# Ordering the rewrite of the per-group attention bias buffer on the Scalar engine in a conv + adaLN transformer block

A Trainium2 kernel in raw Bass, reviewed for correctness before it was run.

## The reference

~~~python
import numpy as np
import jax
import jax.numpy as jnp
def _softmax(x, axis=-1):
    return jax.nn.softmax(x, axis=axis)
def _gelu(x):
    return jax.nn.gelu(x, approximate=True)
def _silu(x):
    return jax.nn.silu(x)
def _sigmoid(x):
    return jax.nn.sigmoid(x)
def _layernorm(x, axis=-1, eps=1e-05):
    m = jnp.mean(x, axis=axis, keepdims=True)
    v = jnp.var(x, axis=axis, keepdims=True)
    return (x - m) / jnp.sqrt(v + eps)
def _scatter_add(tgt, idx, src, axis=0):
    return tgt.at[idx].add(src)
def _segment_sum(src, seg, n):
    return jax.ops.segment_sum(src, seg, n)
kernel_name = 'mk_cond_resid_d2_seqx_r8_1a7272'
def setup_inputs(seed: int=0):
    np.random.seed(seed)
    _w = jnp.asarray
    def _rec_inputs():
        import jax
        import jax.numpy as jnp
        _rk = jax.random.key(seed)
        x = -0.000125 + 0.9999 * jax.random.normal(jax.random.fold_in(_rk, 1), (32, 32, 256), jnp.float32)
        _lenS = 32 - jax.random.randint(jax.random.fold_in(_rk, 7), (32,), 0, max(1, 32 // 4) + 1, jnp.int32)
        _lenS2 = 32 - jax.random.randint(jax.random.fold_in(_rk, 8), (32,), 0, max(1, 32 // 4) + 1, jnp.int32)
        cond_2048 = 0.000782532 + 0.100527 * jax.random.normal(jax.random.fold_in(_rk, 11), (32, 256), jnp.float32)
        return (x, cond_2048)
    x, cond_2048 = _rec_inputs()
    def _L0_cond_setup():
        import jax, jax.numpy as jnp
        import numpy as np
        key = jax.random.key(seed)
        k1, k2 = jax.random.split(key)
        B, T, C, K = (4, 512, 256, 4)
        x = jax.random.normal(k1, (B, T, C), dtype=jnp.float32)
        w = jax.random.normal(k2, (K, 1, C), dtype=jnp.float32) * 0.1
        return {'x': x, 'w': w}
    _L0_cond_all = _L0_cond_setup()
    _L0_cond_in = {k: v for k, v in _L0_cond_all.items() if k in ()}
    del _L0_cond_all
    def _L1_cond_setup():
        import jax, jax.numpy as jnp
        import numpy as np
        DIM = 256
        H = 16
        DH = 128
        INNER = H * DH
        MLP = 4 * DIM
        B, T = (2, 256)
        EPS = 1e-06
        def _ln(x):
            mu = jnp.mean(x, axis=-1, keepdims=True)
            var = jnp.var(x, axis=-1, keepdims=True)
            return (x - mu) * jax.lax.rsqrt(var + EPS)
        key = jax.random.key(seed)
        ks = jax.random.split(key, 12)
        s = 0.02
        return {'x': jax.random.normal(ks[0], (B, T, DIM), jnp.float32), 'timestep_embed': jax.random.normal(ks[1], (B, DIM), jnp.float32), 'ada_w': jax.random.normal(ks[2], (DIM, 6 * DIM), jnp.float32) * s, 'ada_b': jnp.zeros((6 * DIM,), jnp.float32), 'qkv_w': jax.random.normal(ks[3], (DIM, 3 * INNER), jnp.float32) * s, 'qkv_b': jnp.zeros((3 * INNER,), jnp.float32), 'out_w': jax.random.normal(ks[4], (INNER, DIM), jnp.float32) * s, 'out_b': jnp.zeros((DIM,), jnp.float32), 'ffn_w1': jax.random.normal(ks[5], (DIM, MLP), jnp.float32) * s, 'ffn_b1': jnp.zeros((MLP,), jnp.float32), 'ffn_w2': jax.random.normal(ks[6], (MLP, DIM), jnp.float32) * s, 'ffn_b2': jnp.zeros((DIM,), jnp.float32)}
    _L1_cond_all = _L1_cond_setup()
    _L1_cond_in = {k: v for k, v in _L1_cond_all.items() if k in ('ada_w', 'ada_b', 'qkv_w', 'qkv_b', 'out_w', 'out_b', 'ffn_w1', 'ffn_b1', 'ffn_w2', 'ffn_b2')}
    del _L1_cond_all
    return {'x': x, 'cond_2048': cond_2048, 'L1_cond_ada_w': _L1_cond_in['ada_w'], 'L1_cond_ada_b': _L1_cond_in['ada_b'], 'L1_cond_qkv_w': _L1_cond_in['qkv_w'], 'L1_cond_qkv_b': _L1_cond_in['qkv_b'], 'L1_cond_out_w': _L1_cond_in['out_w'], 'L1_cond_out_b': _L1_cond_in['out_b'], 'L1_cond_ffn_w1': _L1_cond_in['ffn_w1'], 'L1_cond_ffn_b1': _L1_cond_in['ffn_b1'], 'L1_cond_ffn_w2': _L1_cond_in['ffn_w2'], 'L1_cond_ffn_b2': _L1_cond_in['ffn_b2']}
def reference(x, cond_2048, L1_cond_ada_w, L1_cond_ada_b, L1_cond_qkv_w, L1_cond_qkv_b, L1_cond_out_w, L1_cond_out_b, L1_cond_ffn_w1, L1_cond_ffn_b1, L1_cond_ffn_w2, L1_cond_ffn_b2):
    import jax
    import jax.numpy as jnp
    def _L0_cond_ref(x, w):
        import jax, jax.numpy as jnp
        import numpy as np
        K = w.shape[0]
        C = x.shape[-1]
        y = jax.lax.conv_general_dilated(x, w, window_strides=(1,), padding=[(K - 1, 0)], dimension_numbers=('NHC', 'HIO', 'NHC'), feature_group_count=C)
        return y
    def _L1_cond_ref(x, timestep_embed, ada_w, ada_b, qkv_w, qkv_b, out_w, out_b, ffn_w1, ffn_b1, ffn_w2, ffn_b2):
        import jax, jax.numpy as jnp
        import numpy as np
        DIM = 256
        H = 16
        DH = 128
        INNER = H * DH
        MLP = 4 * DIM
        B, T = (2, 256)
        EPS = 1e-06
        def _ln(x):
            mu = jnp.mean(x, axis=-1, keepdims=True)
            var = jnp.var(x, axis=-1, keepdims=True)
            return (x - mu) * jax.lax.rsqrt(var + EPS)
        Bc, Tc, D = x.shape
        ada = (timestep_embed @ ada_w + ada_b)[:, None, :]
        shift1, scale1, gate1, shift2, scale2, gate2 = jnp.split(ada, 6, axis=-1)
        x1 = _ln(x) * (1.0 + scale1) + shift1
        qkv = (x1 @ qkv_w + qkv_b).reshape(Bc, Tc, 3, H, DH)
        q, k, v = (qkv[:, :, 0], qkv[:, :, 1], qkv[:, :, 2])
        scale = DH ** (-0.5)
        attn = jnp.einsum('bthd,bshd->bhts', q, k) * scale
        attn = jax.nn.softmax(attn, axis=-1)
        attn_out = jnp.einsum('bhts,bshd->bthd', attn, v).reshape(Bc, Tc, INNER)
        attn_out = attn_out @ out_w + out_b
        x = x + gate1 * attn_out
        x2 = _ln(x) * (1.0 + scale2) + shift2
        h = jax.nn.gelu(x2 @ ffn_w1 + ffn_b1, approximate=False)
        x = x + gate2 * (h @ ffn_w2 + ffn_b2)
        return x
    x = x + _L0_cond_ref(x, cond_2048[:, None, :])
    x = x + _L1_cond_ref(x, cond_2048, L1_cond_ada_w, L1_cond_ada_b, L1_cond_qkv_w, L1_cond_qkv_b, L1_cond_out_w, L1_cond_out_b, L1_cond_ffn_w1, L1_cond_ffn_b1, L1_cond_ffn_w2, L1_cond_ffn_b2)
    return x
_drawn_inputs = setup_inputs
def setup_inputs(seed=0):
    import zlib
    import numpy as np
    out = dict(_drawn_inputs(seed))
    spreads = {'L1_cond_ada_b': (0.0, 0.8),
     'L1_cond_qkv_b': (0.0, 0.8),
     'L1_cond_out_b': (0.0, 2.0),
     'L1_cond_ffn_b1': (0.0, 0.8),
     'L1_cond_ffn_b2': (0.0, 2.0)}
    factors = {'L1_cond_ada_w': 8.0,
     'L1_cond_qkv_w': 8.0,
     'L1_cond_out_w': 8.0,
     'L1_cond_ffn_w1': 8.0,
     'L1_cond_ffn_w2': 8.0}
    for name, (base, spread) in spreads.items():
        noise = np.random.default_rng([zlib.crc32(name.encode()), seed]).standard_normal(out[name].shape)
        drawn = base * np.exp(spread * noise) if base else spread * noise
        out[name] = jnp.asarray(drawn.astype(out[name].dtype))
    for name, factor in factors.items():
        out[name] = (out[name] * factor).astype(out[name].dtype)
    return out
~~~

## The kernel before

This version failed with a data race:

~~~text
RaceCondition: Single-core race (core 0)
WRITE(bg) without proper synchronization with prior op READ(bg) which is Activation instruction #114, but this WRITE is only synchronized with Activation instructions through #113.
Prior Instruction I-486 : ACT Activation wait:S[attn_out]>=R[Activation_tmp_483] out=[dt.float32r@oh_set+1024:[[2048, 128], [1, 512]]] in=[dt.float32@bank4_set:[[512, 128], [1, 512]], dt.float32@bg_set+10:[[12, 128], [1, 1]], 1, 0] func=ActivationFunctionType.Identity  update:S[attn_out_high]++1
Current Instruction I-495 : ACT Activation out=[dt.float32@bg_set+8:[[12, 128], [1, 4]]] in=[dt.float32@bT_set:R[Activation_tmp_493][[72, 128], [1, 4]], 0, 1, 0] func=ActivationFunctionType.Copy  update:S[group_biases_copied]++1
~~~

~~~python
from contextlib import ExitStack
import concourse.bass as bass
from concourse import mybir
F32 = mybir.dt.float32
F32R = mybir.dt.float32r
ALU = mybir.AluOpType
ACT = mybir.ActivationFunctionType
AX_X = mybir.AxisListType.X
P = 128
HALVES = 2
EPS = 1e-6
def cond_resid_block_kernel(nc, x, cond, ada_w, ada_b, qkv_w, qkv_b, out_w, out_b,
                            ffn_w1, ffn_b1, ffn_w2, ffn_b2, out):
    B, T, C = x.shape
    TOK = B * T
    CT = C // P
    INNER = out_w.shape[0]
    NH = INNER // P
    GH = 4
    NG = NH // GH
    HT = TOK // HALVES
    HB = B // HALVES
    TG = HT // P
    QB = P // T
    MLP = ffn_w1.shape[1]
    MT = MLP // P
    ADA = ada_w.shape[1] // P
    SCALE = float(P) ** -0.5
    PIECE = 512
    UNIT_BANKS = 2 * GH + TG
    assert T == 32 and HT == PIECE and GH * P == PIECE and CT == 2 and MT == 8
    B_QKV, B_ADA = 0, 3 * NH
    B_OUT = B_ADA + ADA
    B_F1 = B_OUT + CT
    B_F2 = B_F1 + MT
    NBIAS = B_F2 + CT
    SHIFT1, SCALE1, GATE1, SHIFT2, SCALE2, GATE2 = range(6)
    DVE_LAGS = list(range(1, 13))
    PE_LAGS = [0] + list(range(13, T))
    ND = len(PE_LAGS) * CT
    DVE_CONV_OPS = CT * (len(DVE_LAGS) + 1)
    with ExitStack() as ctx:
        def sb(name, shape, dt=F32):
            return ctx.enter_context(nc.sbuf_tensor(name, shape, dt))
        def sem(name):
            return ctx.enter_context(nc.semaphore(name))
        x0 = sb("x0", [P, CT, TOK])
        xc = sb("xc", [P, CT, TOK])
        x1h = sb("x1h", [P, CT, TOK], F32R)
        x1l = sb("x1l", [P, CT, TOK], F32R)
        yacc = sb("yacc", [P, CT, TOK])
        raw = sb("raw", [P, 8 * PIECE])
        wh = sb("wh", [P, 8 * PIECE], F32R)
        wl = sb("wl", [P, 8 * PIECE], F32R)
        pool = sb("pool", [P, 16 * PIECE])
        pt = sb("pt", [P, HALVES, TG, GH, P])
        oh = sb("oh", [P, GH, HT], F32R)
        ol = sb("ol", [P, GH, HT], F32R)
        sd = sb("sd", [P, PIECE])
        pe_ = sb("pexp", [P, PIECE])
        pn = sb("pnorm", [P, PIECE])
        hh = sb("hh", [P, MT, HT], F32R)
        hl = sb("hl", [P, MT, HT], F32R)
        adaw = sb("adaw", [P, CT, ada_w.shape[1]])
        ident = sb("ident", [P, P])
        ones = sb("ones", [P, P])
        rows = sb("rows", [NBIAS, P])
        crow = sb("crow", [B, C])
        bT = sb("bT", [P, NBIAS])
        condT = sb("condT", [P, CT, B])
        adaT = sb("adaT", [P, ADA, B])
        bg = sb("bg", [P, 3, GH])
        mx = sb("mx", [P, GH * TG])
        sm = sb("sm", [P, GH * TG])
        rc = sb("rc", [P, GH * TG])
        ve = sb("ve", [P, TG])
        rs = sb("rs", [P, TG])
        mhalf = sb("mhalf", [P, TG])
        q_sb = pool[:, 0:2048].rearrange("p (h t) -> p h t", h=GH)
        k_sb = pool[:, 2048:4096].rearrange("p (h t) -> p h t", h=GH)
        v_sb = pool[:, 4096:8192].rearrange("p (s g n) -> p s g n", s=HALVES, g=TG)
        diag = pool[:, 0:ND * P].rearrange("p (n c) -> p n c", c=P)
        xtok = pool[:, 6144:8192].rearrange("p (n c) -> p n c", c=C)
        hf = q_sb
        sq2 = k_sb
        otok = v_sb
        banks = [ctx.enter_context(nc.psum_tensor(f"bank{i}", [P, 512], F32)) for i in range(8)]
        PB, S_BANK, OB, YB = banks[0:3], banks[3], banks[4:6], banks[6:8]
        s_xin, s_row, s_adaw = sem("x_loaded"), sem("rows_loaded"), sem("adaw_loaded")
        s_xinb = sem("x_loaded_second")
        s_raw = [sem(f"raw_{n}_loaded") for n in ("q", "k", "v", "o")]
        s_const, s_id0, s_zero = sem("constants_set"), sem("ident_zeroed"), sem("pt_zeroed")
        s_bt, s_btc = sem("biases_transposed"), sem("biases_copied")
        s_bg = sem("group_biases_copied")
        s_xt, s_xe, s_xeb = sem("x_transposed"), sem("x_copied"), sem("x_copied_second")
        s_diag, s_cpe, s_cdve = sem("diagonals_built"), sem("conv_pe_done"), sem("conv_dve_steps")
        s_adap, s_adat = sem("ada_product"), sem("ada_steps")
        s_in, s_mean, s_xm, s_sq = sem("ln_input"), sem("ln_mean"), sem("ln_centred"), sem("ln_squares")
        s_var, s_ve, s_rs, s_rb = sem("ln_var"), sem("ln_var_eps"), sem("ln_rstd"), sem("ln_rstd_spread")
        s_mod, s_x1f, s_hi, s_lo = sem("ln_steps"), sem("x1_full"), sem("x1_high"), sem("x1_low")
        s_whi, s_wlo = sem("weights_high"), sem("weights_low")
        s_proj, s_ev = sem("projections"), sem("projections_copied")
        s_s, s_mx, s_sd, s_e = sem("scores"), sem("score_max"), sem("scores_less_max"), sem("exps")
        s_sum, s_rc, s_pn, s_pt = sem("exp_sums"), sem("sum_recips"), sem("probs"), sem("probs_transposed")
        s_pv, s_ohi, s_olo = sem("attn_out"), sem("attn_out_high"), sem("attn_out_low")
        s_y, s_ya = sem("out_proj"), sem("out_proj_added")
        s_res = sem("residual_steps")
        s_f1, s_hf, s_hhi, s_hlo = sem("ffn_hidden"), sem("gelu_done"), sem("hidden_high"), sem("hidden_low")
        s_f2, s_fin, s_ft, s_fe = sem("ffn_out"), sem("result_steps"), sem("result_transposed"), sem("result_copied")
        s_out = sem("stored")
        def half(t, ct, n):
            return t[:, ct, n * HT:(n + 1) * HT]
        def by_batch(ap):
            return ap.rearrange("p (b t) -> p b t", t=T)
        def ada(chunk, ct, n):
            v = adaT[:, CT * chunk + ct, n * HB:(n + 1) * HB]
            return v.unsqueeze(2).to_broadcast([P, HB, T])
        def ln_in(n, ct):
            return half(xc, ct, n) if n < 2 else half(yacc, ct, n - 2)
        def ln_c(n, ct):
            return half(yacc, ct, n) if n < 2 else half(x0, ct, n - 2)
        def ln_sq(n, ct):
            return half(x0, ct, n) if n < 2 else sq2[:, CT * (n - 2) + ct, :]
        LN_BANK = [YB[0], YB[0], PB[0], OB[0]]
        x_v = x.rearrange("(n q) t c -> (q t) n c", q=QB)
        out_v = out.rearrange("(n q) t c -> (q t) n c", q=QB)
        qkv_v = qkv_w.rearrange("(k p) n -> p k n", p=P)
        block = ctx.enter_context(nc.Block())
        @block.sync
        def _(sp):
            sp.dma_start(crow[:, :], cond).then_inc(s_row, 16)
            sp.dma_start(xtok[:, 0:TG, :], x_v[:, 0:TG, :]).then_inc(s_xin, 16)
            for at, src in ((B_QKV, qkv_b), (B_ADA, ada_b), (B_OUT, out_b), (B_F1, ffn_b1), (B_F2, ffn_b2)):
                n = src.shape[0] // P
                sp.dma_start(rows[at:at + n, :], src.rearrange("(n p) -> n p", p=P)).then_inc(s_row, 16)
            sp.dma_start(xtok[:, TG:2 * TG, :], x_v[:, TG:2 * TG, :]).then_inc(s_xinb, 16)
            sp.dma_start(adaw[:, :, :], ada_w.rearrange("(k p) n -> p k n", p=P)).then_inc(s_adaw, 16)
            def load_group(hg):
                for i in range(3):
                    if not isinstance(hg, int):
                        sp.wait_ge(s_wlo, hg * 8 - 8 + 2 * i + 2)
                    sp.dma_start(raw[:, 1024 * i:1024 * (i + 1)].rearrange("p (k n) -> p k n", k=CT),
                                 qkv_v[:, :, bass.ds(hg * PIECE + i * INNER, PIECE)]).then_inc(s_raw[i], 16)
                if not isinstance(hg, int):
                    sp.wait_ge(s_wlo, hg * 8)
                sp.dma_start(raw[:, 3072:4096].rearrange("p (h n) -> p h n", h=GH),
                             out_w[bass.ds(hg * PIECE, PIECE), :].rearrange("(h p) n -> p h n", p=P))\
                    .then_inc(s_raw[3], 16)
            load_group(0)
            with sp.Fori(1, NG) as hg:
                load_group(hg)
            w1_v = ffn_w1.rearrange("(k p) n -> p k n", p=P)
            w2_v = ffn_w2.rearrange("(k p) n -> p k n", p=P)
            for i in range(4):
                sp.wait_ge(s_wlo, 8 * (NG - 1) + 2 * i + 2)
                dst = raw[:, 1024 * i:1024 * (i + 1)]
                if i < 2:
                    sp.dma_start(dst, w1_v[:, i, :]).then_inc(s_raw[i], 16)
                else:
                    sp.dma_start(dst.rearrange("p (k n) -> p k n", k=4), w2_v[:, 4 * (i - 2):4 * (i - 1), :])\
                        .then_inc(s_raw[i], 16)
            for n in range(2 * HALVES):
                sp.wait_ge(s_fe, n + 1)
                sp.dma_start(out_v[:, 2 * n:2 * n + 2, :],
                             otok[:, 0, n, :].rearrange("p (m c) -> p m c", c=C)).then_inc(s_out, 16)
            sp.wait_ge(s_out, 16 * 2 * HALVES)
        @block.gpsimd
        def _(g):
            g.memset(ident[:, :], 0.0).then_inc(s_id0, 1)
            g.wait_ge(s_id0, 1)
            g.affine_select(out=ident[:, :], in_=ident[:, :], compare_op=ALU.not_equal, fill=1.0,
                            base=0, pattern=[[-1, P]], channel_multiplier=1).then_inc(s_const, 1)
            g.memset(ones[:, :], 1.0 / C).then_inc(s_const, 1)
            g.memset(mhalf[:, :], -0.5).then_inc(s_const, 1)
            g.wait_ge(s_const, 3)
            g.memset(pt[:, :, :, :, :], 0.0).then_inc(s_zero, 1)
            def low_parts(hg, pieces):
                for p in pieces:
                    cols = slice(PIECE * p, PIECE * (p + 1))
                    g.wait_ge(s_whi, hg * 8 + (p + 1))
                    g.tensor_tensor(wl[:, cols], raw[:, cols], wh[:, cols].bitcast(F32), ALU.subtract)\
                        .then_inc(s_wlo, 1)
            def rstd(n):
                g.wait_ge(s_ve, n + 1)
                g.tensor_tensor(rs[:, :], ve[:, :], mhalf[:, :], ALU.pow).then_inc(s_rs, 1)
            low_parts(0, range(0, 4))
            rstd(0)
            low_parts(0, range(4, 6))
            rstd(1)
            low_parts(0, range(6, 8))
            low_parts(1, range(0, 6))
            with g.Fori(1, NG) as hg:
                low_parts(hg, range(6, 8))
                low_parts(hg + 1, range(0, 6))
            rstd(2)
            low_parts(NG, range(6, 8))
            def hidden_low(n, m):
                g.wait_ge(s_hhi, MT * n + m + 1)
                g.tensor_tensor(hl[:, m, :], hf[:, m % 4, :], hh[:, m, :].bitcast(F32), ALU.subtract)\
                    .then_inc(s_hlo, 1)
            for m in range(4):
                hidden_low(0, m)
            rstd(3)
            for m in range(4, MT):
                hidden_low(0, m)
            for m in range(MT):
                hidden_low(1, m)
        @block.scalar
        def _(a):
            def high_parts(hg, pieces):
                first = isinstance(hg, int) and hg == 0
                for p in pieces:
                    cols = slice(PIECE * p, PIECE * (p + 1))
                    if p % 2 == 0:
                        a.wait_ge(s_raw[p // 2], hg * 16 + 16)
                        if not first:
                            if p < 6:
                                a.wait_ge(s_proj, hg * 24 - 8 + 4 * (p // 2))
                            else:
                                a.wait_ge(s_y, hg * 4)
                    a.activation(wh[:, cols], raw[:, cols], ACT.Copy).then_inc(s_whi, 1)
            a.wait_ge(s_bt, 1)
            a.activation(condT[:, :, :], S_BANK[:, 128:128 + CT * B].rearrange("p (k b) -> p k b", k=CT),
                         ACT.Copy).then_inc(s_btc, 1)
            a.wait_ge(s_const, 1)
            a.wait_ge(s_btc, 1)
            for n in range(ND):
                j, ct = PE_LAGS[n // CT], n % CT
                a.activation(diag[:, n, :], ident[:, :], ACT.Copy,
                             scale=condT[:, ct, T - 1 - j:T - j]).then_inc(s_diag, 1)
                if n in (7, 9):
                    cb = (n - 7) // 2
                    a.wait_ge(s_xt, 3 + cb)
                    a.activation(half(x0, cb, 1), YB[cb][:, :], ACT.Copy).then_inc(s_xeb, 1)
                if n == 11:
                    a.wait_ge(s_bt, 2)
                    a.activation(bT[:, :], PB[2][:, 0:NBIAS], ACT.Copy).then_inc(s_btc, 1)
            high_parts(0, range(0, 4))
            def squares(n):
                for ct in range(CT):
                    a.wait_ge(s_xm, CT * n + ct + 1)
                    a.activation(ln_sq(n, ct), ln_c(n, ct), ACT.Square).then_inc(s_sq, 1)
            def x1_high(n):
                for ct in range(CT):
                    a.wait_ge(s_x1f, CT * n + ct + 1)
                    a.activation(half(x1h, ct, n % 2), ln_c(n, ct), ACT.Copy).then_inc(s_hi, 1)
            squares(0)
            high_parts(0, range(4, 6))
            x1_high(0)
            def evac(hg, u, j):
                a.wait_ge(s_proj, hg * 24 + (12 * u + j + 1))
                src = PB[j % 3][:, :]
                if j < 2 * GH:
                    dst = (q_sb if j < GH else k_sb)[:, j % GH, :]
                    a.activation(dst, src, ACT.Identity, bias=bg[:, j // GH, j % GH:j % GH + 1])\
                        .then_inc(s_ev, 1)
                else:
                    a.activation(v_sb[:, u, j - 2 * GH, :], src, ACT.Copy).then_inc(s_ev, 1)
            def exps(hg, back, units):
                a.wait_ge(s_sd, hg * 2 + (units + 1))
                a.activation(pe_[:, :], sd[:, :], ACT.Exp, scale=SCALE).then_inc(s_e, 1)
            def o_high(hg, prev):
                for h in range(GH):
                    a.wait_ge(s_pv, hg * 8 + (4 * prev + h + 1))
                    a.activation(oh[:, h, :], OB[h % 2][:, :], ACT.Identity,
                                 bias=bg[:, 2, h:h + 1]).then_inc(s_ohi, 1)
            def group_biases(hg, part, width):
                src = bT[:, B_QKV:B_QKV + 3 * NH].rearrange("p (w g h) -> p w g h", w=3, g=NG)
                a.activation(bg[:, part:part + width, :], src[:, part:part + width, bass.ds(hg, 1), :]
                             .rearrange("p w g h -> p w (g h)"), ACT.Copy).then_inc(s_bg, 1)
            def body(hg, first):
                group_biases(hg, 0, 2)
                a.wait_ge(s_bg, hg * 2 + 1)
                for j in range(UNIT_BANKS):
                    evac(hg, 0, j)
                    if j == 1 and not first:
                        exps(hg, None, -1)
                    if first and j == 7:
                        squares(1)
                if first:
                    x1_high(1)
                if not first:
                    o_high(hg, -1)
                group_biases(hg, 2, 1)
                a.wait_ge(s_bg, hg * 2 + 2)
                for j in range(UNIT_BANKS):
                    evac(hg, 1, j)
                    if j == 1:
                        exps(hg, None, 0)
                    if j == 2:
                        high_parts(hg, range(6, 8))
                    if j == 5:
                        high_parts(hg + 1, range(0, 2))
                    if j == 9:
                        high_parts(hg + 1, range(2, 4))
                high_parts(hg + 1, range(4, 6))
                o_high(hg, 0)
            a.wait_ge(s_btc, 2)
            body(0, True)
            with a.Fori(1, NG) as hg:
                body(hg, False)
            exps(NG - 1, None, 1)
            o_high_last = NG - 1
            for h in range(GH):
                a.wait_ge(s_pv, o_high_last * 8 + 4 + h + 1)
                a.activation(oh[:, h, :], OB[h % 2][:, :], ACT.Identity,
                             bias=bg[:, 2, h:h + 1])\
                    .then_inc(s_ohi, 1)
                if h == 1:
                    squares(2)
            high_parts(NG, range(6, 8))
            x1_high(2)
            def hidden(n, m):
                a.wait_ge(s_f1, MT * n + m + 1)
                if MT * n + m >= 4:
                    a.wait_ge(s_hlo, MT * n + m - 3)
                a.activation(hf[:, m % 4, :], PB[m % 3][:, :], ACT.Gelu,
                             bias=bT[:, B_F1 + m:B_F1 + m + 1]).then_inc(s_hf, 1)
                a.wait_ge(s_hf, MT * n + m + 1)
                a.activation(hh[:, m, :], hf[:, m % 4, :], ACT.Copy).then_inc(s_hhi, 1)
            for m in range(MT):
                hidden(0, m)
                if m == 2:
                    squares(3)
            x1_high(3)
            for m in range(MT):
                hidden(1, m)
            for n in range(1, 2 * HALVES, 2):
                a.wait_ge(s_ft, n + 1)
                a.activation(otok[:, 0, n, :], OB[1][:, :], ACT.Copy).then_inc(s_fe, 1)
        @block.vector
        def _(v):
            for ct in range(CT):
                v.wait_ge(s_xt, ct + 1)
                v.tensor_copy(half(x0, ct, 0), OB[ct][:, :]).then_inc(s_xe, 1)
            def conv(n):
                base = n * DVE_CONV_OPS
                step = 0
                for j in DVE_LAGS:
                    for ct in range(CT):
                        xs = by_batch(half(x0, ct, n))
                        acc = by_batch(half(xc, ct, n))
                        w = condT[:, ct, T - 1 - j:T - j]
                        if j == 1:
                            v.scalar_tensor_tensor(out=acc[:, :, 1:], in0=xs[:, :, :T - 1], scalar=w,
                                                   in1=xs[:, :, 1:], op0=ALU.mult, op1=ALU.add).then_inc(s_cdve, 1)
                            v.tensor_copy(acc[:, :, 0:1], xs[:, :, 0:1]).then_inc(s_cdve, 1)
                            step += 2
                            continue
                        v.wait_ge(s_cdve, base + (step - 1 if j > 2 else 2 * (ct + 1)))
                        v.scalar_tensor_tensor(out=acc[:, :, j:], in0=xs[:, :, :T - j], scalar=w,
                                               in1=acc[:, :, j:], op0=ALU.mult, op1=ALU.add).then_inc(s_cdve, 1)
                        step += 1
                for ct in range(CT):
                    v.wait_ge(s_cdve, base + step)
                    v.wait_ge(s_cpe, CT * n + ct + 1)
                    src = (PB if n == 0 else OB)[ct][:, :]
                    v.tensor_tensor(half(xc, ct, n), half(xc, ct, n), src, ALU.add).then_inc(s_in, 1)
            def centre(n):
                v.wait_ge(s_mean, n + 1)
                v.wait_ge(s_in, CT * (n + 1))
                for ct in range(CT):
                    v.tensor_tensor(ln_c(n, ct), ln_in(n, ct), LN_BANK[n][:, :], ALU.subtract)\
                        .then_inc(s_xm, 1)
            def var_eps(n):
                v.wait_ge(s_var, n + 1)
                v.tensor_scalar(ve[:, :], LN_BANK[n][:, 0:TG], EPS, None, ALU.add).then_inc(s_ve, 1)
            def modulate(n):
                shift, scale = (SHIFT1, SCALE1) if n < 2 else (SHIFT2, SCALE2)
                hn = n % 2
                v.wait_ge(s_rb, n + 1)
                v.wait_ge(s_sq, CT * (n + 1))
                for ct in range(CT):
                    v.tensor_tensor(ln_c(n, ct), ln_c(n, ct), LN_BANK[n][:, :], ALU.mult).then_inc(s_mod, 1)
                for ct in range(CT):
                    v.wait_ge(s_mod, 4 * n + ct + 1)
                    c = by_batch(ln_c(n, ct))
                    v.tensor_tensor(c, c, ada(scale, ct, hn), ALU.mult).then_inc(s_mod, 1)
                for ct in range(CT):
                    v.wait_ge(s_mod, 4 * n + ct + 3)
                    c = by_batch(ln_c(n, ct))
                    v.tensor_tensor(c, c, ada(shift, ct, hn), ALU.add).then_inc(s_x1f, 1)
                for ct in range(CT):
                    v.wait_ge(s_hi, CT * n + ct + 1)
                    v.tensor_tensor(half(x1l, ct, hn), ln_c(n, ct), half(x1h, ct, hn).bitcast(F32),
                                    ALU.subtract).then_inc(s_lo, 1)
            v.wait_ge(s_btc, 1)
            v.wait_ge(s_xe, CT)
            conv(0)
            centre(0)
            v.wait_ge(s_adap, 1)
            v.wait_ge(s_btc, 2)
            v.tensor_tensor(adaT[:, :, :], PB[2][:, 0:ADA * B].rearrange("p (m b) -> p m b", b=B),
                            bT[:, B_ADA:B_ADA + ADA].unsqueeze(2).to_broadcast([P, ADA, B]),
                            ALU.add).then_inc(s_adat, 1)
            v.wait_ge(s_adat, 1)
            for chunk in (SCALE1, SCALE2):
                part = adaT[:, CT * chunk:CT * (chunk + 1), :]
                v.tensor_scalar(part, part, 1.0, None, ALU.add).then_inc(s_adat, 1)
            v.wait_ge(s_adat, 3)
            var_eps(0)
            modulate(0)
            v.wait_ge(s_xeb, CT)
            conv(1)
            centre(1)
            var_eps(1)
            modulate(1)
            v.wait_ge(s_zero, 1)
            def softmax_front(hg, u):
                scores = S_BANK[:, :].rearrange("p (n k) -> p n k", k=T)
                v.wait_ge(s_s, hg * 2 + (u + 1))
                v.tensor_reduce(mx[:, :], scores, AX_X, ALU.max).then_inc(s_mx, 1)
                v.wait_ge(s_mx, hg * 2 + (u + 1))
                v.tensor_tensor(sd[:, :].rearrange("p (n k) -> p n k", k=T), scores,
                                mx[:, :].unsqueeze(2).to_broadcast([P, GH * TG, T]), ALU.subtract)\
                    .then_inc(s_sd, 1)
            def softmax_back(hg, u):
                e3 = pe_[:, :].rearrange("p (n k) -> p n k", k=T)
                v.wait_ge(s_e, hg * 2 + (u + 1))
                v.tensor_reduce(sm[:, :], e3, AX_X, ALU.add).then_inc(s_sum, 1)
                v.wait_ge(s_sum, hg * 2 + (u + 1))
                v.reciprocal(rc[:, :], sm[:, :]).then_inc(s_rc, 1)
                v.wait_ge(s_rc, hg * 2 + (u + 1))
                v.tensor_tensor(pn[:, :].rearrange("p (n k) -> p n k", k=T), e3,
                                rc[:, :].unsqueeze(2).to_broadcast([P, GH * TG, T]), ALU.mult)\
                    .then_inc(s_pn, 1)
                v.wait_ge(s_pn, hg * 2 + (u + 1))
                for b in range(QB):
                    rows_b = slice(T * b, T * (b + 1))
                    dst = pt[rows_b, u, :, :, T * b:T * (b + 1)].rearrange("p g h q -> p (g h) q")
                    v.transpose(dst, pn[rows_b, :].rearrange("p (n k) -> p n k", k=T)).then_inc(s_pt, 1)
            def o_low(hg, prev, h):
                group = hg if prev >= 0 else hg - 1
                v.wait_ge(s_ohi, hg * 8 + (4 * prev + h + 1))
                v.scalar_tensor_tensor(out=ol[:, h, :], in0=OB[h % 2][:, :],
                                       scalar=bT[:, bass.ds(group * GH + (2 * NH + h), 1)],
                                       in1=oh[:, h, :].bitcast(F32), op0=ALU.add, op1=ALU.subtract)\
                    .then_inc(s_olo, 1)
            def add_y(hg, prev, first=False):
                hn = prev % 2
                for ct in range(CT):
                    v.wait_ge(s_y, hg * 4 + (2 * prev + ct + 1))
                    if first:
                        v.tensor_copy(half(yacc, ct, hn), YB[ct][:, :]).then_inc(s_ya, 1)
                    else:
                        v.wait_ge(s_ya, hg * 4 + (2 * prev + ct - 3))
                        v.tensor_tensor(half(yacc, ct, hn), half(yacc, ct, hn), YB[ct][:, :], ALU.add)\
                            .then_inc(s_ya, 1)
            softmax_front(0, 0)
            softmax_back(0, 0)
            for h in range(GH):
                o_low(0, 0, h)
            add_y(0, 0, first=True)
            softmax_front(0, 1)
            softmax_back(0, 1)
            def body(hg, first_b):
                for h in range(GH):
                    o_low(hg, -1, h)
                add_y(hg, -1, first=first_b)
                softmax_front(hg, 0)
                softmax_back(hg, 0)
                for h in range(GH):
                    o_low(hg, 0, h)
                add_y(hg, 0)
                softmax_front(hg, 1)
                softmax_back(hg, 1)
            body(1, True)
            with v.Fori(2, NG) as hg:
                body(hg, False)
            res = [0]
            def residual(n):
                for ct in range(CT):
                    v.wait_ge(s_ya, 2 * (2 * (NG - 1) + n) + ct + 1)
                    y = by_batch(half(yacc, ct, n))
                    v.scalar_tensor_tensor(out=y, in0=y, scalar=bT[:, B_OUT + ct:B_OUT + ct + 1],
                                           in1=ada(GATE1, ct, n), op0=ALU.add, op1=ALU.mult).then_inc(s_res, 1)
                    res[0] += 1
                for ct in range(CT):
                    v.wait_ge(s_res, res[0] - 1 + ct)
                    v.tensor_tensor(half(yacc, ct, n), half(yacc, ct, n), half(xc, ct, n), ALU.add)\
                        .then_inc(s_in, 1)
            def residual_sum(n):
                for ct in range(CT):
                    v.wait_ge(s_in, CT * (n + 2) + ct + 1)
                    v.tensor_tensor(half(xc, ct, n), half(xc, ct, n), half(yacc, ct, n), ALU.add)\
                        .then_inc(s_res, 1)
                    res[0] += 1
            L = NG - 1
            residual(0)
            o_low(L + 1, -1, 0)
            o_low(L + 1, -1, 1)
            centre(2)
            o_low(L + 1, -1, 2)
            o_low(L + 1, -1, 3)
            var_eps(2)
            add_y(L + 1, -1)
            modulate(2)
            residual(1)
            centre(3)
            residual_sum(0)
            residual_sum(1)
            var_eps(3)
            modulate(3)
            def result(n):
                for ct in range(CT):
                    v.wait_ge(s_f2, CT * n + ct + 1)
                    f = by_batch(half(x0, ct, n))
                    v.scalar_tensor_tensor(out=f, in0=by_batch(YB[ct][:, :]),
                                           scalar=bT[:, B_F2 + ct:B_F2 + ct + 1],
                                           in1=ada(GATE2, ct, n), op0=ALU.add, op1=ALU.mult).then_inc(s_fin, 1)
                for ct in range(CT):
                    v.wait_ge(s_fin, 4 * n + ct + 1)
                    v.wait_ge(s_res, res[0])
                    v.tensor_tensor(half(x0, ct, n), half(x0, ct, n), half(xc, ct, n), ALU.add)\
                        .then_inc(s_fin, 1)
                v.wait_ge(s_ft, 2 * n + 1)
                if n:
                    v.wait_ge(s_fe, 2 * n)
                v.tensor_copy(otok[:, 0, 2 * n, :], S_BANK[:, :]).then_inc(s_fe, 1)
            result(0)
            result(1)
        @block.tensor
        def _(pe):
            pe.wait_ge(s_const, 1)
            pe.wait_ge(s_row, 16 * 6)
            for ct in range(CT):
                m = pe.transpose(S_BANK[:, 128 + B * ct:128 + B * (ct + 1)], crow[:, ct * P:(ct + 1) * P],
                                 ident[0:B, 0:B])
            m.then_inc(s_bt, 1)
            pe.transpose(PB[2][:, 0:NBIAS], rows[:, :], ident[0:NBIAS, 0:NBIAS]).then_inc(s_bt, 1)
            def x_transposes(n):
                pe.wait_ge(s_xin if n == 0 else s_xinb, 16)
                for ct in range(CT):
                    for t in range(TG):
                        m = pe.transpose((OB if n == 0 else YB)[ct][:, t * P:(t + 1) * P],
                                         xtok[:, n * TG + t, ct * P:(ct + 1) * P], ident[:, :])
                    m.then_inc(s_xt, 1)
            x_transposes(0)
            x_transposes(1)
            def conv(n, bank):
                for i, j in enumerate(PE_LAGS):
                    for ct in range(CT):
                        if n == 0:
                            pe.wait_ge(s_diag, CT * i + ct + 1)
                        xs = by_batch(half(x0, ct, n))
                        dst = by_batch(bank[ct][:, :])
                        m = pe.matmul(dst[:, :, j:], diag[:, CT * i + ct, :], xs[:, :, :T - j],
                                      start=(i == 0), stop=(i == len(PE_LAGS) - 1))
                        if i == len(PE_LAGS) - 1:
                            m.then_inc(s_cpe, 1)
            def mean(n):
                pe.wait_ge(s_const, 2)
                pe.wait_ge(s_in, CT * (n + 1))
                for ct in range(CT):
                    m = pe.matmul(LN_BANK[n][:, :], ones[:, :], ln_in(n, ct), start=(ct == 0), stop=(ct == CT - 1))
                m.then_inc(s_mean, 1)
            def var(n):
                pe.wait_ge(s_sq, CT * (n + 1))
                for t in range(TG):
                    for ct in range(CT):
                        m = pe.matmul(LN_BANK[n][:, t:t + 1], ln_sq(n, ct)[:, t * P:(t + 1) * P], ones[:, 0:1],
                                      start=(ct == 0), stop=(ct == CT - 1))
                m.then_inc(s_var, 1)
            def spread(n):
                pe.wait_ge(s_rs, n + 1)
                for t in range(TG):
                    m = pe.matmul(LN_BANK[n][:, t * P:(t + 1) * P], rs[:, t:t + 1].to_broadcast([P, P]), ident[:, :],
                                  start=True, stop=True)
                m.then_inc(s_rb, 1)
            pe.wait_ge(s_xe, CT)
            conv(0, PB)
            pe.wait_ge(s_adaw, 16)
            pe.wait_ge(s_btc, 2)
            for m_ in range(ADA):
                for kt in range(CT):
                    m = pe.matmul(PB[2][:, m_ * B:(m_ + 1) * B], adaw[:, kt, m_ * P:(m_ + 1) * P],
                                  condT[:, kt, :], start=(kt == 0), stop=(kt == CT - 1))
            m.then_inc(s_adap, 1)
            pe.wait_ge(s_xeb, CT)
            mean(0)
            var(0)
            spread(0)
            conv(1, OB)
            pe.wait_ge(s_adat, 3)
            def three(dst, w_cols, kt_x, start, stop):
                xh_, xl_ = kt_x
                pe.matmul(dst, wl[:, w_cols], xh_, start=start, stop=False)
                pe.matmul(dst, wh[:, w_cols], xl_, start=False, stop=False)
                return pe.matmul(dst, wh[:, w_cols], xh_, start=False, stop=stop)
            def project(hg, u, hooks):
                first = isinstance(hg, int) and hg == 0
                if first:
                    pe.wait_ge(s_lo, CT * (u + 1))
                toks = slice(u * HT, (u + 1) * HT)
                for j in range(UNIT_BANKS):
                    if j % GH == 0:
                        pe.wait_ge(s_wlo, hg * 8 + (2 * (j // GH) + 2))
                    if not (first and u == 0 and j < 3):
                        pe.wait_ge(s_ev, hg * 24 + (12 * u + j - 2))
                    dst = PB[j % 3][:, :]
                    for kt in range(CT):
                        s, e = kt == 0, kt == CT - 1
                        if j < 2 * GH:
                            c0 = 1024 * (j // GH) + PIECE * kt + P * (j % GH)
                            m = three(dst, slice(c0, c0 + P), (x1h[:, kt, toks], x1l[:, kt, toks]), s, e)
                        else:
                            t0 = u * HT + P * (j - 2 * GH)
                            tk = slice(t0, t0 + P)
                            wc = slice(2048 + PIECE * kt, 2048 + PIECE * (kt + 1))
                            pe.matmul(dst, x1l[:, kt, tk], wh[:, wc], start=s, stop=False)
                            pe.matmul(dst, x1h[:, kt, tk], wl[:, wc], start=False, stop=False)
                            m = pe.matmul(dst, x1h[:, kt, tk], wh[:, wc], start=False, stop=e)
                    m.then_inc(s_proj, 1)
                    if j in hooks:
                        hooks[j]()
            def scores(hg, u):
                pe.wait_ge(s_ev, hg * 24 + (12 * u + 2 * GH))
                if not (isinstance(hg, int) and hg == 0 and u == 0):
                    pe.wait_ge(s_sd, hg * 2 + u)
                for h in range(GH):
                    for t in range(TG):
                        for b in range(QB):
                            c = t * P + b * T
                            m = pe.matmul(S_BANK[b * T:(b + 1) * T, (t * GH + h) * T:(t * GH + h + 1) * T],
                                          q_sb[:, h, c:c + T], k_sb[:, h, c:c + T], start=True, stop=True)
                m.then_inc(s_s, 1)
            def attend(hg, prev, h, first=False):
                hn = prev % 2
                if h == 0:
                    pe.wait_ge(s_pt, hg * 8 + (4 * prev + 4))
                    pe.wait_ge(s_ev, hg * 24 + (12 * prev + 12))
                if not (first and h < 2):
                    pe.wait_ge(s_olo, hg * 8 + (4 * prev + h - 1))
                for t in range(TG):
                    m = pe.matmul(OB[h % 2][:, t * P:(t + 1) * P], v_sb[:, hn, t, h * P:(h + 1) * P],
                                  pt[:, hn, t, h, :], start=True, stop=True)
                m.then_inc(s_pv, 1)
            def out_proj(hg, prev, h, first=False):
                pe.wait_ge(s_olo, hg * 8 + (4 * prev + h + 1))
                if h == 0:
                    pe.wait_ge(s_wlo, (hg if prev >= 0 else hg - 1) * 8 + 8)
                    if not first:
                        pe.wait_ge(s_ya, hg * 4 + 2 * prev)
                for ct in range(CT):
                    c0 = 3072 + C * h + P * ct
                    m = three(YB[ct][:, :], slice(c0, c0 + P), (oh[:, h, :], ol[:, h, :]), h == 0, h == GH - 1)
                    if h == GH - 1:
                        m.then_inc(s_y, 1)
            def attend_rest(hg, prev, first=False, hooks={}):
                for i, (f, h) in enumerate(((out_proj, 0), (attend, 2), (out_proj, 1), (attend, 3),
                                            (out_proj, 2), (out_proj, 3))):
                    f(hg, prev, h, first)
                    if i in hooks:
                        hooks[i]()
            project(0, 0, {5: lambda: mean(1), 8: lambda: var(1), 10: lambda: spread(1)})
            scores(0, 0)
            project(0, 1, {})
            attend(0, 0, 0, True)
            attend(0, 0, 1, True)
            scores(0, 1)
            attend_rest(0, 0, True)
            with pe.Fori(1, NG) as hg:
                for u in range(2):
                    project(hg, u, {})
                    attend(hg, u - 1, 0)
                    attend(hg, u - 1, 1)
                    scores(hg, u)
                    attend_rest(hg, u - 1)
            attend(NG, -1, 0)
            attend(NG, -1, 1)
            attend_rest(NG, -1, False, {0: lambda: mean(2), 3: lambda: var(2)})
            spread(2)
            def ffn1(n, hooks):
                pe.wait_ge(s_lo, CT * (n + 3))
                pe.wait_ge(s_wlo, 8 * NG + 4)
                toks = slice(n * HT, (n + 1) * HT)
                for m_ in range(MT):
                    i = MT * n + m_
                    if m_ >= 3 or n:
                        pe.wait_ge(s_hf, MT * n + (m_ - 2 if m_ >= 3 else 0))
                    for kt in range(CT):
                        c0 = MLP * kt + P * m_
                        m = three(PB[m_ % 3][:, :], slice(c0, c0 + P), (x1h[:, kt, toks], x1l[:, kt, toks]),
                                  kt == 0, kt == CT - 1)
                    m.then_inc(s_f1, 1)
                    if m_ in hooks:
                        hooks[m_]()
            def ffn2(n):
                pe.wait_ge(s_wlo, 8 * NG + 8)
                pe.wait_ge(s_ya, 4 * NG)
                if n:
                    pe.wait_ge(s_fin, 4 * n)
                for k in range(MT):
                    pe.wait_ge(s_hlo, MT * n + k + 1)
                    for ct in range(CT):
                        c0 = 2048 + C * k + P * ct
                        m = three(YB[ct][:, :], slice(c0, c0 + P), (hh[:, k, :], hl[:, k, :]),
                                  k == 0, k == MT - 1)
                        if k == MT - 1:
                            m.then_inc(s_f2, 1)
            def result_transposes(n):
                pe.wait_ge(s_fin, 4 * (n + 1))
                for pair, bank in enumerate((S_BANK, OB[1])):
                    if n:
                        pe.wait_ge(s_fe, 2 * n)
                    for i in range(2):
                        for ct in range(CT):
                            t = 2 * pair + i
                            m = pe.transpose(bank[:, C * i + P * ct:C * i + P * (ct + 1)],
                                             half(x0, ct, n)[:, t * P:(t + 1) * P], ident[:, :])
                    m.then_inc(s_ft, 1)
            ffn1(0, {2: lambda: mean(3), 4: lambda: var(3), 6: lambda: spread(3)})
            ffn2(0)
            ffn1(1, {})
            result_transposes(0)
            ffn2(1)
            result_transposes(1)
_INS = ['x', 'cond_2048', 'L1_cond_ada_w', 'L1_cond_ada_b', 'L1_cond_qkv_w', 'L1_cond_qkv_b', 'L1_cond_out_w',
        'L1_cond_out_b', 'L1_cond_ffn_w1', 'L1_cond_ffn_b1', 'L1_cond_ffn_w2', 'L1_cond_ffn_b2']
_OUTS = [((32, 32, 256), 'float32')]
def kernel(**inputs):
    import numpy as _np
    import concourse.bacc as _bacc
    from concourse import mybir as _mybir
    from concourse.bass_utils import run_bass_kernel_spmd as _run
    nc = _bacc.Bacc("TRN2", target_bir_lowering=False, num_devices=1)
    arrays, args = {}, []
    for name in _INS:
        a = _np.ascontiguousarray(inputs[name])
        arrays[f"in_{name}_dram"] = a
        args.append(nc.dram_tensor(f"in_{name}_dram", a.shape, _mybir.dt.from_np(a.dtype), kind="ExternalInput").ap())
    for i, (shape, dtype) in enumerate(_OUTS):
        dt = _mybir.dt.from_np(_np.dtype(dtype))
        args.append(nc.dram_tensor(f"out_{i}_dram", shape, dt, kind="ExternalOutput").ap())
    cond_resid_block_kernel(nc, *args)
    r = _run(nc, [arrays], core_ids=[0])
    got = tuple(r.results[0][f"out_{i}_dram"] for i in range(len(_OUTS)))
    return got[0]
~~~

## The change

The kernel keeps one small buffer, `bg`, with the q, k and v biases of the current head group, and the Scalar engine refills it once per group from `bT`. The change makes each refill inside the loop wait until every activation that used the old biases has completed. The q/k part waits on the count of evacuated projections and the v part on the count of attention outputs copied. A `sem_inc` on a new semaphore, `s_bgfree`, follows each wait, ahead of the copy.

~~~diff
--- before.py
+++ after.py
@@ -90,9 +90,9 @@
         s_xinb = sem("x_loaded_second")
         s_raw = [sem(f"raw_{n}_loaded") for n in ("q", "k", "v", "o")]
         s_const, s_id0, s_zero = sem("constants_set"), sem("ident_zeroed"), sem("pt_zeroed")
         s_bt, s_btc = sem("biases_transposed"), sem("biases_copied")
-        s_bg = sem("group_biases_copied")
+        s_bgfree, s_bg = sem("group_biases_free"), sem("group_biases_copied")
         s_xt, s_xe, s_xeb = sem("x_transposed"), sem("x_copied"), sem("x_copied_second")
         s_diag, s_cpe, s_cdve = sem("diagonals_built"), sem("conv_pe_done"), sem("conv_dve_steps")
         s_adap, s_adat = sem("ada_product"), sem("ada_steps")
         s_in, s_mean, s_xm, s_sq = sem("ln_input"), sem("ln_mean"), sem("ln_centred"), sem("ln_squares")
@@ -264,8 +264,14 @@
                     a.wait_ge(s_pv, hg * 8 + (4 * prev + h + 1))
                     a.activation(oh[:, h, :], OB[h % 2][:, :], ACT.Identity,
                                  bias=bg[:, 2, h:h + 1]).then_inc(s_ohi, 1)
             def group_biases(hg, part, width):
+                if not isinstance(hg, int):
+                    if part == 0:
+                        a.wait_ge(s_ev, hg * 24)
+                    else:
+                        a.wait_ge(s_ohi, hg * 8)
+                    a.sem_inc(s_bgfree, 1)
                 src = bT[:, B_QKV:B_QKV + 3 * NH].rearrange("p (w g h) -> p w g h", w=3, g=NG)
                 a.activation(bg[:, part:part + width, :], src[:, part:part + width, bass.ds(hg, 1), :]
                              .rearrange("p w g h -> p w (g h)"), ACT.Copy).then_inc(s_bg, 1)
             def body(hg, first):
~~~

## The check

The check is the build for the chip, then a run in the instruction-level simulator with its race detector on. The run must end, and the outputs must be finite and agree with the reference within bounds. The ways it can end:

A. it passes
B. a data race: two accesses to the same memory (SBUF, PSUM or DRAM) that nothing orders, a PSUM bank conflict among them
C. a semaphore race: a wait that different increments can meet, or an increment or clear that is not ordered with a wait and can change what the wait sees
D. deadlock or hang: instructions wait on each other for ever, whether the build finds the cycle, the simulator stops, or the run times out
E. NaN or inf turns up in an output or on the way
F. wrong values: finite, but they differ from the reference by more than the check allows
G. a read of memory that was never written or still holds another tile's data, or an access out of bounds
H. the build refuses the kernel: no space, an operand or instruction that the hardware rules do not allow, or a check of the builder such as low-precision accumulation
I. the chip stops the program with an error

## The review, before the run

**The reported race.** `bg[:, 2]` is read by `o_high(hg - 1, 0)` and `o_high(hg, -1)`, then rewritten by `group_biases(hg, 2, 1)`. `s_ohi` stands at 4 after group 0 and at 8 after `o_high(1, -1)`, in general 8·hg at the refill. `a.wait_ge(s_ohi, hg * 8)` therefore covers the last reader. `bg[:, 0:2]` is read by the q/k evacuations. `s_ev` gains 24 per group, so `a.wait_ge(s_ev, hg * 24)` covers them too. Both waits concern earlier work of the same engine, so they cannot deadlock. Nothing waits on `s_bgfree`. The only doubt is whether the builder accepts `a.sem_inc`. Refill to use is ordered by `s_bg` at 2hg+1 and 2hg+2.

The old run stopped in trip 1, so everything later needs checking.

**Loop, hg = 1..3**
- `wh`/`wl`: `s_proj >= 24hg-8+4i` is exactly the last reader of part i. `s_y >= 4hg` covers the out weights. Pool follows through `s_whi`.
- `raw`: each reload waits on `s_wlo`, which implies both the Scalar and Pool reads.
- Projection banks: `s_ev >= 24hg+12u+j-2` frees the bank used three steps back, and 12 is a multiple of 3.
- `OB`: `s_olo` at 4U+h-1 (U = unit) frees the bank of h-2. `o_low` waits `s_ohi`, so Scalar and Vector never read one bank together.
- `oh`, `ol`, `pt`, `pn`, `pe_`, `sd`: ordered by the chain `s_pt` → `s_pv` → `s_ohi` → `s_olo`, or by `s_sd`/`s_e`.
- `yacc`: `s_ya` at 2U+ct-3 names the previous add to the same half.

**Tail**
- `mean(2)` writes `PB[0]` after `s_ev >= 96`. `mean(3)` writes `OB[0]` after `s_olo >= 32`.
- `centre(2)` lies between `o_low` 1 and 2. Scalar's `squares(2)` sits after `o_high` 1. No cycle appears.
- `hf` reuse waits `s_hlo` four back. `hh`/`hl` of half 1 follow `ffn2(0)` in PE order.
- `s_res` ends at 8 and `s_fin` at 8, matching their waits.

**Numerics.** Folding the v bias in after the softmax is valid because each row sums to 1. The result 2·xc + gate1·attn + gate2·ffn matches the reference. The three-term split products keep precision. Bias offsets total 72.

**Least trusted place: `s_fe`.** It is the only semaphore incremented by two engines. Vector does `v.tensor_copy(otok[:, 0, 2 * n, :], S_BANK[:, :]).then_inc(s_fe, 1)` after `s_ft >= 2n+1`. Scalar does `a.activation(otok[:, 0, n, :], OB[1][:, :], ACT.Copy).then_inc(s_fe, 1)` for n = 1, 3 after `s_ft >= n+1`.

In the first half, PE raises `s_ft` to 1 and then 2 with no wait between the two banks. Nothing orders Scalar's copy after Vector's. SP runs `sp.wait_ge(s_fe, n + 1)` and stores tile n.

For n = 0 the threshold is 1, and either increment can meet it. If Scalar's lands first, SP stores `otok[:, 0, 0, :]` before Vector has filled it. The threshold 3 for tile 2 has the same fault. Thresholds 2 and 4 need all increments issued so far and are sound, as are PE's and Vector's waits for 2.

Vector will probably finish first in simulated time, so the values may come out right. The ordering is still unproven. Elsewhere the code avoids this: `s_xe` and `s_xeb` are separate, `s_xin` and `s_xinb` are separate, and `s_row` is waited on only at its full total. The Trainium skill's DMA page warns of the same counting mistake when two transfers in flight share a semaphore.

A detector that follows semaphore increments should object here. One that trusts the observed order would let it pass.

Chances: A 31%, B 11%, C 45%, D 2%, E 1%, F 3%, G 1%, H 5%, I 1%.

Forecast: C

## The result

The version failed with a semaphore race.

~~~text
SemaphoreRace: SP (I-113) waits for semaphore $160 result_copied >= 1, which can be met by DVE (I-1228) (incremented it to 1) and also by Activation (I-710) (incremented it to 2): on hardware the wait may pass after either.
~~~

## The repair

A later version passed the same check. Against the failing version:

~~~diff
--- before.py
+++ after.py
@@ -106,7 +106,7 @@
         s_y, s_ya = sem("out_proj"), sem("out_proj_added")
         s_res = sem("residual_steps")
         s_f1, s_hf, s_hhi, s_hlo = sem("ffn_hidden"), sem("gelu_done"), sem("hidden_high"), sem("hidden_low")
-        s_f2, s_fin, s_ft, s_fe = sem("ffn_out"), sem("result_steps"), sem("result_transposed"), sem("result_copied")
+        s_f2, s_fin, s_ft, s_fe = sem("ffn_out"), sem("result_steps"), sem("result_transposed"), (sem("result_copied_v"), sem("result_copied_a"))
         s_out = sem("stored")
         def half(t, ct, n):
             return t[:, ct, n * HT:(n + 1) * HT]
@@ -160,7 +160,7 @@
                     sp.dma_start(dst.rearrange("p (k n) -> p k n", k=4), w2_v[:, 4 * (i - 2):4 * (i - 1), :])\
                         .then_inc(s_raw[i], 16)
             for n in range(2 * HALVES):
-                sp.wait_ge(s_fe, n + 1)
+                sp.wait_ge(s_fe[n % 2], n // 2 + 1)
                 sp.dma_start(out_v[:, 2 * n:2 * n + 2, :],
                              otok[:, 0, n, :].rearrange("p (m c) -> p m c", c=C)).then_inc(s_out, 16)
             sp.wait_ge(s_out, 16 * 2 * HALVES)
@@ -333,7 +333,7 @@
                 hidden(1, m)
             for n in range(1, 2 * HALVES, 2):
                 a.wait_ge(s_ft, n + 1)
-                a.activation(otok[:, 0, n, :], OB[1][:, :], ACT.Copy).then_inc(s_fe, 1)
+                a.activation(otok[:, 0, n, :], OB[1][:, :], ACT.Copy).then_inc(s_fe[1], 1)
         @block.vector
         def _(v):
             for ct in range(CT):
@@ -520,9 +520,7 @@
                     v.tensor_tensor(half(x0, ct, n), half(x0, ct, n), half(xc, ct, n), ALU.add)\
                         .then_inc(s_fin, 1)
                 v.wait_ge(s_ft, 2 * n + 1)
-                if n:
-                    v.wait_ge(s_fe, 2 * n)
-                v.tensor_copy(otok[:, 0, 2 * n, :], S_BANK[:, :]).then_inc(s_fe, 1)
+                v.tensor_copy(otok[:, 0, 2 * n, :], S_BANK[:, :]).then_inc(s_fe[0], 1)
             result(0)
             result(1)
         @block.tensor
@@ -708,7 +706,7 @@
                 pe.wait_ge(s_fin, 4 * (n + 1))
                 for pair, bank in enumerate((S_BANK, OB[1])):
                     if n:
-                        pe.wait_ge(s_fe, 2 * n)
+                        pe.wait_ge(s_fe[pair], n)
                     for i in range(2):
                         for ct in range(CT):
                             t = 2 * pair + i
~~~

## Why

**Where the fault is.** `s_fe` (`result_copied`) counts copies into `otok` made by two engines. Vector increments it with `v.tensor_copy(otok[:, 0, 2 * n, :], S_BANK[:, :]).then_inc(s_fe, 1)`. Scalar increments it with `a.activation(otok[:, 0, n, :], OB[1][:, :], ACT.Copy).then_inc(s_fe, 1)`. SP then reads the count as if it named a tile: `sp.wait_ge(s_fe, n + 1)` is followed by the store of `otok[:, 0, n, :]`.

**Why nothing orders the two increments.** In `result_transposes(0)` PE waits for `s_fin`, transposes into `S_BANK` and raises `s_ft` to 1. It then transposes into `OB[1]` and raises `s_ft` to 2. For n = 0 there is no wait between the two banks.

Vector's `result(0)` copies after `s_ft >= 1`, and Scalar's first result copy runs after `s_ft >= 2`. PE does not wait for Vector's copy before raising `s_ft` to 2, and Scalar does not wait for it either.

**How the message comes about.** Only n = 0 of SP's loop gives the threshold 1. In the simulated run Vector brought `s_fe` to 1 and Scalar brought it to 2, so in that run the expected copy met the wait. The tool objects because the other order is equally allowed. If Scalar's increment came first, SP could pass at 1 and start the store of tile 0 before Vector had finished copying it.

**The other thresholds.** The wait for 3, which guards tile 2, has the same form. PE starts the second half only after `s_fe >= 2`, and then either engine's second copy can make the count 3. The failing run shows only the first case, and no report for 3 was seen.

Thresholds 2 and 4 need every copy that can have been issued by then, so their counts are sound by the code. The evidence does not settle whether the tool would have accepted them.

**What the change had to do with it.** Nothing. The `s_fe` lines are the same in the version before, whose run stopped at the `bg` race. The new waits in `group_biases` and `s_bgfree` are untouched by the repair, and the repaired version passes. The `bg` race is therefore gone. Whether `a.sem_inc(s_bgfree, 1)` is needed for that is not settled.

**What the repair does.** It makes `s_fe` a pair with one semaphore per producing engine. These lines carry the cure:
- the pair of semaphores, `sem("result_copied_v")` and `sem("result_copied_a")`;
- `.then_inc(s_fe[0], 1)` on Vector and `.then_inc(s_fe[1], 1)` on Scalar;
- `sp.wait_ge(s_fe[n % 2], n // 2 + 1)` on SP.

SP now waits for `s_fe[0]` at 1, `s_fe[1]` at 1, `s_fe[0]` at 2 and `s_fe[1]` at 2. Each value can be produced by exactly one copy, the one that fills the tile being stored. This orders store after copy, so it is a real cure and not merely a way to quiet the check.

**The remaining lines follow from the split.** PE's `pe.wait_ge(s_fe[pair], n)` now waits, before refilling a bank, for the copy that read that bank. Vector's `v.wait_ge(s_fe, 2 * n)` is dropped. It was redundant, because `result(1)` waits for `s_ft >= 3`, which PE in the failing version raises only after its own `pe.wait_ge(s_fe, 2 * n)`, the same count.

## On a chip

Yes, it could: if Scalar's copy finished before Vector's, SP could store `otok[:, 0, 0, :]` while it still held old `v_sb` data, and wrong finite rows could reach the output with no error. This rests on the code and on the Trainium skill's architecture page, which says the engines run their own instruction streams and meet only through semaphores. How often that order would occur is not shown; in the simulated run Vector came first.

## The review in hindsight

The review forecast C and named the semaphore, both increments and the threshold that the tool reported. The deciding step was to list which engines increment each semaphore. That led to "It is the only semaphore incremented by two engines", and a check of the other `then_inc` lines bears this out.

It then asked what orders the two increments and found that "PE raises `s_ft` to 1 and then 2 with no wait between the two banks." From there "For n = 0 the threshold is 1, and either increment can meet it" says in substance what the tool's message says.

It also kept the changed lines separate from the fault. It found the `bg` waits sound with counts of 24 and 8 per group, and looked further because the old run had stopped early. Its remark that the values may come out right agrees with the order the tool reports. No real flaw shows. Its claim that thresholds 2 and 4 are sound follows from the code, but no run tested it.

## What to carry to other kernels

For each semaphore, list the engines that increment it. If there are two or more, a wait below the total they can have reached by then may be met by the wrong one, even when the simulated order happens to be right. Give each producer its own semaphore when the consumer needs a particular item. When a version failed early in its run, review everything after that point as untested, however small the change.
